# A change to a kernel

A Trainium2 kernel in raw Bass. Each change is traced through the code before it is run; then its result is given, and at the end why.

## The inputs

The reference program's inputs, by name, type and shape:

~~~text
dense_ctx: float32 [512, 16]
ids: int32 [512, 26]
tbl_0: float32 [1000, 32]
tbl_1: float32 [125000, 32]
tbl_2: float32 [12500, 32]
tbl_3: float32 [125000, 32]
tbl_4: float32 [1250, 32]
tbl_5: float32 [125000, 32]
tbl_6: float32 [12500, 32]
tbl_7: float32 [1250, 32]
tbl_8: float32 [125000, 32]
tbl_9: float32 [1000, 32]
tbl_10: float32 [125000, 32]
tbl_11: float32 [12500, 32]
tbl_12: float32 [1000, 32]
tbl_13: float32 [125000, 32]
tbl_14: float32 [1250, 32]
tbl_15: float32 [1000, 32]
tbl_16: float32 [125000, 32]
tbl_17: float32 [12500, 32]
tbl_18: float32 [1000, 32]
tbl_19: float32 [12500, 32]
tbl_20: float32 [1000, 32]
tbl_21: float32 [1000, 32]
tbl_22: float32 [1250, 32]
tbl_23: float32 [1000, 32]
tbl_24: float32 [1000, 32]
tbl_25: float32 [1000, 32]
W_top1: float32 [272, 512]
b_top1: float32 [512]
W_top2: float32 [512, 256]
b_top2: float32 [256]
W_top3: float32 [256, 1]
L0_rec_W1: float32 [128, 26, 26]
L0_rec_b1: float32 [128]
L0_rec_W2: float32 [128, 128, 26]
L0_rec_b2: float32 [128]
~~~

## The kernel

This version passes the check below.

~~~python
import concourse.bass as bass
from concourse import mybir
from concourse.alu_op_type import AluOpType as ALU
from contextlib import ExitStack
FIELDS, K, BATCH, HID = 26, 32, 512, 128
CHUNK = 128
CHUNKS = BATCH // CHUNK
QUADS = 4
GROUPS = CHUNK // QUADS
STARTS, SIZES = (0, 10, 18), (10, 8, 8)
D, E, F = 0, 1, 2
PARTS = (E, F, D)
ND, NE, NF = SIZES
TRI = [n * (n + 1) // 2 for n in SIZES]
ROWS_AT = (0, TRI[0], TRI[0] + TRI[1])
ONE = sum(TRI)
NY = ONE + 1
NEF = NE * NF
NX = NEF + NE + NF
CY = FIELDS + 1
CX = ND + 1
PCOLS = NY + NX
CROSS = NEF + ND * (NE + NF)
MROWS = CROSS // 2
DEEP = ND // 2
RCOLS = NY + CROSS
WRAP = tuple(n // 2 - 1 for n in SIZES)
EMB_AT = (0, ND + WRAP[0], ND + NE + WRAP[0] + WRAP[1])
EMB_COLS = FIELDS + sum(WRAP)
YB, XB = 4, 8
U1, U2 = 512, 256
def shift_row(part, s):
    n = SIZES[part]
    return ROWS_AT[part] + (s * n if s <= n // 2 else (n - s) * n + s)
def tower_kernel(nc, dense_t, ids, tables, w_top1, b_top1, w_top2, b_top2, w_top3, w1, b1, w2t, b2, out):
    f32, i32 = mybir.dt.float32, mybir.dt.int32
    ACT = mybir.ActivationFunctionType
    assert NY == 128 and NEF == 64 and NE == NF and CROSS == NE * (ND + NF) + NF * ND and ND % 2 == 0
    with ExitStack() as ctx:
        def sb(name, shape, dt=f32):
            return ctx.enter_context(nc.sbuf_tensor(name, shape, dt))
        def sem(name):
            return ctx.enter_context(nc.semaphore(name))
        def view(t, offset, dims, at=0, parts=128):
            row = 1
            for n in t.shape[1:]:
                row *= n
            return bass.AP(t, at * row + offset, [[row, parts]] + [list(d) for d in dims])
        ids_all = sb("ids_all", [128, CHUNKS, FIELDS], i32)
        rows = sb("rows", [128, FIELDS, K])
        emb = sb("emb", [128, GROUPS, EMB_COLS])
        blk = sb("blk", [128, GROUPS, QUADS, CY])
        prod = sb("prod", [128, GROUPS, PCOLS])
        t_y = sb("t_y", [NY, CY, CHUNK])
        t_x = sb("t_x", [128, 1 + DEEP, CHUNK])
        t_f = sb("t_f", [128, ND, CHUNK])
        w1_raw = sb("w1_raw", [128, FIELDS, FIELDS])
        wq = sb("wq", [128, FIELDS, FIELDS])
        w2 = sb("w2", [128, FIELDS, HID])
        wq_y = sb("wq_y", [128, NY])
        wq_cross = sb("wq_cross", [128, 3, CROSS])
        r = sb("r", [128, FIELDS, RCOLS])
        s_x = sb("s_x", [128, ND, NEF])
        v_y = sb("v_y", [NY, FIELDS, HID])
        v_x = sb("v_x", [2 * NEF, DEEP, HID])
        u_y = sb("u_y", [NY, HID])
        u_m = sb("u_m", [MROWS, 2, HID])
        m_x = sb("m_x", [MROWS, 2, CHUNK])
        ident = sb("ident", [128, 128])
        b2_col = sb("b2_col", [128, 1])
        kb2 = sb("kb2", [128, 1])
        z = sb("z", [128, 2, CHUNK])
        dense = sb("dense", [16, BATCH])
        wt1 = sb("wt1", [128, 2, U1])
        wt1d = sb("wt1d", [16, U1])
        bt1 = sb("bt1", [128, U1 // 128])
        wt2 = sb("wt2", [128, U1 // 128, U2])
        bt2 = sb("bt2", [128, U2 // 128])
        wt3 = sb("wt3", [128, U2 // 128])
        h1 = sb("h1", [128, U1 // 128, CHUNK])
        h2 = sb("h2", [128, U2 // 128, CHUNK])
        y = sb("y", [1, BATCH])
        bank = [ctx.enter_context(nc.psum_tensor(f"bank{n}", [128, 512], f32)) for n in range(8)]
        ps_y, ps_x = bank[0:2], bank[2:4]
        ps_z = bank[4:6]
        ps_h1 = (bank[6], bank[7], bank[4], bank[5])
        ps_h2, ps_out = (bank[6], bank[7]), bank[4]
        ids_loaded, w1_loaded, w2_loaded, b1_loaded = sem("ids_loaded"), sem("w1_loaded"), sem("w2_loaded"), sem("b1_loaded")
        mlp_loaded, b2_loaded = sem("mlp_loaded"), sem("b2_loaded")
        rows_in = [sem(f"rows_in{p}") for p in range(3)]
        rows_used = [sem(f"rows_used{p}") for p in range(3)]
        presets = sem("presets")
        ident_ready = sem("ident_ready")
        dve_done = sem("dve_done")
        wq_ready = sem("wq_ready")
        cross_mm, cross_out = sem("cross_mm"), sem("cross_out")
        cross_added = sem("cross_added")
        turned, turned_out = sem("turned"), sem("turned_out")
        kb2_ready = sem("kb2_ready")
        pairs_ready = sem("pairs_ready")
        blk_copied = sem("blk_copied")
        prod_ready = sem("prod_ready")
        y_mm, x_mm = sem("y_mm"), sem("x_mm")
        y_out, x_out = sem("y_out"), sem("x_out")
        z2_mm, z1_mm, z2_out, z1_out = sem("z2_mm"), sem("z1_mm"), sem("z2_out"), sem("z1_out")
        m_moved = sem("m_moved")
        h1_mm, h1_out, h2_mm, h2_out = sem("h1_mm"), sem("h1_out"), sem("h2_mm"), sem("h2_out")
        out_mm, out_out, stored = sem("out_mm"), sem("out_out"), sem("stored")
        NYB, NXB = GROUPS // YB, GROUPS // XB
        TURN_U = [("uy", 0, 1), ("um", 0, 2)]
        TURN_V = [("vy", n, min(4, FIELDS - n)) for n in range(0, FIELDS, 4)] + [("vx", n, min(4, DEEP - n)) for n in range(0, DEEP, 4)]
        U1T, U2T = U1 // 128, U2 // 128
        M_LOADS = (1 + ND) * 16
        CROSS_BANKS = 6
        TURN_BANKS = (6, 7) + (5, 4, 6, 7, 0, 1, 2, 3, 4)
        GATED = 5
        block = ctx.enter_context(nc.Block())
        @block.sync
        def _(sp):
            sp.dma_start(ids_all[:, :, :], ids.rearrange("(c p) f -> p c f", p=CHUNK)).then_inc(ids_loaded, 16)
            sp.dma_start(w1_raw[:, :, :], w1).then_inc(w1_loaded, 16)
            half = FIELDS // 2
            sp.dma_start(w2[:, 0:half, :], w2t[:, 0:half, :]).then_inc(w2_loaded, 16)
            sp.dma_start(w2[:, half:, :], w2t[:, half:, :]).then_inc(w2_loaded, 16)
            sp.dma_start(wt1[:, :, :], w_top1[0:2 * HID, :].rearrange("(t p) n -> p t n", p=128)).then_inc(mlp_loaded, 16)
            sp.dma_start(wt1d[:, :], w_top1[2 * HID:, :]).then_inc(mlp_loaded, 16)
            sp.dma_start(dense[:, :], dense_t).then_inc(mlp_loaded, 16)
            sp.dma_start(wt2[:, :, :], w_top2.rearrange("(t p) n -> p t n", p=128)).then_inc(mlp_loaded, 16)
            sp.dma_start(bt1[:, :], b_top1).then_inc(mlp_loaded, 16)
            sp.dma_start(bt2[:, :], b_top2).then_inc(mlp_loaded, 16)
            sp.dma_start(wt3[:, :], w_top3).then_inc(mlp_loaded, 16)
            def move_m(c, first):
                sp.wait_ge(x_out, NXB * (c + 1))
                if not first:
                    sp.wait_ge(z1_mm, c)
                sp.dma_start(m_x[0:NEF, 0, :], t_x[NEF:2 * NEF, 0, :]).then_inc(m_moved, 16)
                for j in range(ND):
                    n, row = divmod(NEF + j * (NE + NF), MROWS)
                    sp.dma_start(m_x[row:row + NE + NF, n, :], t_f[NEF:NX, j, :]).then_inc(m_moved, 16)
            move_m(0, True)
            with sp.Fori(1, CHUNKS) as c:
                move_m(c, False)
            sp.wait_ge(out_out, CHUNKS)
            sp.dma_start(out, y[:, :]).then_inc(stored, 16)
            sp.wait_ge(stored, 16)
        MLP_LOADS = 7 * 16
        @block.gpsimd
        def _(pool):
            pool.memset(ident[:, :], 0.0).then_inc(ident_ready, 1)
            pool.wait_ge(ident_ready, 1)
            pool.affine_select(out=ident[:, :], in_=ident[:, :], compare_op=ALU.not_equal, fill=1.0, base=0,
                               pattern=[[-1, 128]], channel_multiplier=1).then_inc(ident_ready, 1)
            pool.wait_ge(ids_loaded, 16)
            for c in range(CHUNKS):
                for p in PARTS:
                    if c > 0:
                        pool.wait_ge(rows_used[p], c)
                    for f in range(STARTS[p], STARTS[p] + SIZES[p]):
                        pool.indirect_dma_start(
                            rows[:, f, :], None, tables[f],
                            bass.IndirectOffsetOnAxis(ap=ids_all[:, c, f:f + 1], axis=0)).then_inc(rows_in[p], 16)
        def diagonal(part, s):
            return view(wq, STARTS[part] * (FIELDS + 1) + s, [(FIELDS + 1, SIZES[part] - s)])
        def blk_views(p, q):
            here = slice(32 * q, 32 * q + 32)
            return (blk[here, :, q, 1 + STARTS[p]:1 + STARTS[p] + SIZES[p]],
                    emb[here, :, EMB_AT[p]:EMB_AT[p] + SIZES[p]])
        @block.vector
        def _(dve):
            steps = [0]
            def settle(instruction):
                steps[0] += 1
                instruction.then_inc(dve_done, 1)
                dve.wait_ge(dve_done, steps[0])
            dve.wait_ge(w1_loaded, 16)
            settle(dve.tensor_tensor(wq[:, :, :], w1_raw[:, :, :], w1_raw[:, :, :].rearrange("p a b -> p b a"), ALU.add))
            settle(dve.tensor_copy(view(wq, 0, [(FIELDS + 1, FIELDS)]), view(w1_raw, 0, [(FIELDS + 1, FIELDS)])))
            d0, e0, f0 = STARTS
            for p in range(3):
                for s in range(SIZES[p]):
                    at = shift_row(p, s)
                    dve.tensor_copy(wq_y[:, at:at + SIZES[p] - s], diagonal(p, s))
            def block_of(out_t, offset, a0, na, c0, nc_):
                step = nc_
                if isinstance(offset, tuple):
                    offset, step = offset
                return dve.tensor_copy(view(out_t, offset, [(step, na), (1, nc_)]), wq[:, a0:a0 + na, c0:c0 + nc_])
            block_of(wq_cross, 0, e0, NE, f0, NF)
            block_of(wq_cross, NEF, d0, ND, e0, NE + NF)
            block_of(wq_cross, (CROSS, ND + NF), e0, NE, d0, ND)
            block_of(wq_cross, (CROSS + ND, ND + NF), e0, NE, f0, NF)
            block_of(wq_cross, CROSS + NE * (ND + NF), f0, NF, d0, ND)
            block_of(wq_cross, 2 * CROSS, f0, NF, d0, ND + NE)
            block_of(wq_cross, 2 * CROSS + NF * (ND + NE), e0, NE, d0, ND).then_inc(wq_ready, 1)
            settle(dve.memset(blk[:, :, :, :], 0.0))
            for q in range(QUADS):
                dve.memset(blk[32 * q:32 * q + 32, :, q, 0:1], 1.0)
            dve.memset(prod[:, :, ONE:ONE + 1], 1.0).then_inc(presets, 1)
            def products(c, first):
                for p in PARTS:
                    at, size = STARTS[p], SIZES[p]
                    dve.wait_ge(rows_in[p], 16 * size * (c + 1))
                    col = EMB_AT[p]
                    if not first:
                        dve.wait_ge(blk_copied, 2 * c)
                    dve.transpose(emb[:, :, col + size:col + size + WRAP[p]].rearrange("p g f -> p f g"),
                                  rows[:, at:at + WRAP[p], :])
                    dve.transpose(emb[:, :, col:col + size].rearrange("p g f -> p f g"),
                                  rows[:, at:at + size, :]).then_inc(rows_used[p], 1)
                    dve.wait_ge(rows_used[p], c + 1)
                    if p == PARTS[0] and not first:
                        dve.wait_ge(x_mm, NXB * c)
                    if p == D:
                        for q in range(QUADS):
                            dve.tensor_copy(*blk_views(p, q))
                    n, rows_at, gs = size, ROWS_AT[p], (EMB_COLS, GROUPS)
                    shifts = (n + 1) // 2
                    last = dve.tensor_tensor(view(prod, rows_at, [(PCOLS, GROUPS), (n, shifts), (1, n)]),
                                             view(emb, col, [gs, (0, shifts), (1, n)]),
                                             view(emb, col, [gs, (1, shifts), (1, n)]), ALU.mult)
                    if n % 2 == 0:
                        last = dve.tensor_tensor(prod[:, :, rows_at + n * shifts:rows_at + n * shifts + n // 2],
                                                 emb[:, :, col:col + n // 2], emb[:, :, col + n // 2:col + n], ALU.mult)
                    if p == F:
                        dve.tensor_tensor(view(prod, NY, [(PCOLS, GROUPS), (NF, NE), (1, NF)]),
                                          view(emb, EMB_AT[E], [gs, (1, NE), (0, NF)]),
                                          view(emb, EMB_AT[F], [gs, (0, NE), (1, NF)]), ALU.mult)
                        last = dve.tensor_copy(view(prod, NY + NEF, [(PCOLS, GROUPS), (NE, 2), (1, NE)]),
                                               view(emb, EMB_AT[E], [gs, (EMB_AT[F] - EMB_AT[E], 2), (1, NE)]))
                        last.then_inc(pairs_ready, 1)
                last.then_inc(prod_ready, 1)
            products(0, True)
            dve.wait_ge(cross_out, FIELDS)
            other, single = NY, NY + NEF
            wide = ND + NE
            def add_cross(which):
                for s in range(which, ND):
                    rows_at = shift_row(D, s)
                    dst = view(r, e0 * RCOLS + rows_at, [(1, ND - s), (RCOLS, NE + NF)])
                    src = single + ((s * RCOLS) if which == 0 else s * (NE + NF))
                    dve.tensor_tensor(dst, dst, view(r, src, [(RCOLS + NE + NF, ND - s), (1, NE + NF)]), ALU.add)
                part_row = ROWS_AT[F] - ROWS_AT[E]
                part_src = NE * RCOLS
                for s in range(which, NE):
                    rows_at, n = shift_row(E, s), NE - s
                    src = e0 * RCOLS + other + ((s * RCOLS) if which == 0 else s * wide)
                    dst = view(r, rows_at, [(part_row, 2), (1, n), (RCOLS, ND)])
                    dve.tensor_tensor(dst, dst, view(r, src, [(part_src, 2), (RCOLS + wide, n), (1, ND)]), ALU.add)
                    dst = view(r, f0 * RCOLS + rows_at, [(part_row - part_src, 2), (1, n), (RCOLS, NE)])
                    dve.tensor_tensor(dst, dst, view(r, src + ND, [(part_src, 2), (RCOLS + wide, n), (1, NE)]), ALU.add)
                dst = view(r, NY, [(NF, NE), (1, NF), (RCOLS, ND)])
                tail = NY + NE * wide
                if which == 0:
                    src = view(r, f0 * RCOLS + tail, [(ND, NE), (RCOLS, NF), (1, ND)])
                else:
                    src = view(r, e0 * RCOLS + tail, [(RCOLS, NE), (ND, NF), (1, ND)])
                sum_t = dst if which == 0 else view(s_x, 0, [(NF, NE), (1, NF), (NEF, ND)])
                return dve.tensor_tensor(sum_t, dst, src, ALU.add)
            settle(add_cross(0))
            add_cross(1).then_inc(cross_added, 1)
            with dve.Fori(1, CHUNKS) as c:
                products(c, False)
        @block.scalar
        def _(act):
            act.dma_start(wq_y[:, ONE:ONE + 1], b1).then_inc(b1_loaded, 16)
            act.dma_start(b2_col[:, :], b2).then_inc(b2_loaded, 16)
            act.wait_ge(b2_loaded, 16)
            act.activation(kb2[:, :], b2_col[:, :], ACT.Copy, scale=float(K)).then_inc(kb2_ready, 1)
            act.wait_ge(kb2_ready, 1)
            def turn_out(turns, first):
                for n, (what, c0, m) in enumerate(turns):
                    dst = {"uy": None, "um": u_m, "vx": v_x, "vy": v_y}[what]
                    src = bank[TURN_BANKS[first + n]]
                    act.wait_ge(turned, first + n + 1)
                    if what == "uy":
                        ins = act.activation(u_y[:, :], src[0:NY, 0:HID], ACT.Copy)
                    else:
                        ins = act.activation(dst[:, c0:c0 + m, :].rearrange("p c h -> p (c h)"),
                                             src[0:dst.shape[0], 0:m * HID], ACT.Copy)
                    ins.then_inc(turned_out, 1)
            def blk_copy(c, first):
                for p in (E, F):
                    act.wait_ge(rows_used[p], c + 1)
                    if not first:
                        act.wait_ge(x_mm, NXB * c)
                    for q in range(QUADS):
                        ins = act.activation(*blk_views(p, q), ACT.Copy)
                    ins.then_inc(blk_copied, 1)
            def t_out(c, between=None):
                for n in range(NYB):
                    if between:
                        between(c - 1, n)
                    act.wait_ge(y_mm, NYB * c + n + 1)
                    act.activation(
                        view(t_y, n * YB, [(32, QUADS), (CHUNK, CY), (1, YB)], parts=NY),
                        view(ps_y[n % 2], 0, [(CY, QUADS), (1, CY), (QUADS * CY, YB)], parts=NY),
                        ACT.Copy).then_inc(y_out, 1)
                    if n % 2 == 1:
                        m = n // 2
                        act.wait_ge(x_mm, NXB * c + m + 1)
                        for dst, first_slot, first_col, step, cols, at, src_at, parts in (
                                (t_x, 0, 0, 2, 1 + DEEP, NEF, 0, NEF),
                                (t_x, 1, 1, 2, DEEP, 0, 0, NEF),
                                (t_f, 0, 1, 1, ND, NEF, NEF, NE + NF)):
                            ins = act.activation(
                                view(dst, first_slot * CHUNK + m * XB, [(32, QUADS), (CHUNK, cols), (1, XB)], at, parts),
                                view(ps_x[m % 2], first_col, [(CX, QUADS), (step, cols), (QUADS * CX, XB)], src_at, parts),
                                ACT.Copy)
                        ins.then_inc(x_out, 1)
            def z_out(c, which, mm, done, bias):
                act.wait_ge(mm, c + 1)
                if bias is None:
                    act.activation(z[:, which, :], ps_z[which][:, 0:CHUNK], ACT.Copy).then_inc(done, 1)
                else:
                    act.activation(z[:, which, :], ps_z[which][:, 0:CHUNK], ACT.Identity, bias=bias).then_inc(done, 1)
            def relu(c, tiles, mm, done, dst, src, bias):
                for t in range(tiles):
                    act.wait_ge(mm, tiles * c + t + 1)
                    act.activation(dst[:, t, :], src[t][:, 0:CHUNK], ACT.Relu,
                                   bias=bias[:, t:t + 1]).then_inc(done, 1)
            def out_copy(c):
                act.wait_ge(out_mm, c + 1)
                act.activation(y[0:1, bass.ts(c, CHUNK)], ps_out[0:1, 0:CHUNK], ACT.Copy).then_inc(out_out, 1)
            def perceptron(c, step):
                if step == 0:
                    relu(c, U1T, h1_mm, h1_out, h1, ps_h1, bt1)
                    relu(c, U2T, h2_mm, h2_out, h2, ps_h2, bt2)
                if step == 2:
                    out_copy(c)
            for c in range(FIELDS):
                act.wait_ge(cross_mm, c + 1)
                act.activation(r[:, c, :], bank[c % CROSS_BANKS][:, 0:RCOLS], ACT.Copy).then_inc(cross_out, 1)
                if c == FIELDS - GATED - 1:
                    turn_out(TURN_U, 0)
                    act.wait_ge(presets, 1)
                    blk_copy(0, True)
            t_out(0)
            turn_out(TURN_V, len(TURN_U))
            blk_copy(1, False)
            act.wait_ge(mlp_loaded, MLP_LOADS)
            z_out(0, 1, z2_mm, z2_out, kb2[:, 0:1])
            z_out(0, 0, z1_mm, z1_out, None)
            with act.Fori(1, CHUNKS - 1) as c:
                t_out(c, perceptron)
                blk_copy(c + 1, False)
                z_out(c, 1, z2_mm, z2_out, kb2[:, 0:1])
                z_out(c, 0, z1_mm, z1_out, None)
            t_out(CHUNKS - 1, perceptron)
            z_out(CHUNKS - 1, 1, z2_mm, z2_out, kb2[:, 0:1])
            z_out(CHUNKS - 1, 0, z1_mm, z1_out, None)
            for step in range(NYB):
                perceptron(CHUNKS - 1, step)
        @block.tensor
        def _(pe):
            part_of = [p for p in range(3) for _ in range(SIZES[p])]
            pe.wait_ge(wq_ready, 1)
            pe.wait_ge(w2_loaded, 32)
            pe.wait_ge(b1_loaded, 16)
            busy = {4: (turned_out, 2), 6: (y_out, NYB), 8: (x_out, NXB), 10: (turned_out, 4)}
            def turn(turns, first):
                for n, (what, c0, m) in enumerate(turns):
                    at = first + n
                    if at in busy:
                        pe.wait_ge(*busy[at])
                    ps = bank[TURN_BANKS[at]]
                    for j in range(m):
                        if what == "uy":
                            src = wq_y[:, :]
                        elif what == "um":
                            src = wq_cross[:, D, j * MROWS:(j + 1) * MROWS]
                        elif what == "vy":
                            src = r[:, c0 + j, 0:NY]
                        else:
                            src = view(s_x, 2 * (c0 + j) * NEF, [(1, 2 * NEF)])
                        ins = pe.transpose(ps[0:{"um": MROWS}.get(what, 128), j * HID:(j + 1) * HID], src, ident[:, :])
                    ins.then_inc(turned, 1)
            def t_matmuls(c, first, between=None):
                pe.wait_ge(prod_ready, c + 1)
                pe.wait_ge(blk_copied, 2 * (c + 1))
                for n in range(NYB):
                    if between:
                        between(c - 1, n)
                    if not first or n >= 2:
                        pe.wait_ge(y_out, NYB * c + n - 1)
                    for j in range(YB):
                        g = n * YB + j
                        ins = pe.matmul(ps_y[n % 2][0:NY, j * QUADS * CY:(j + 1) * QUADS * CY], prod[:, g, 0:NY],
                                        blk[:, g, :, :].rearrange("p q c -> p (q c)"), start=True, stop=True)
                    ins.then_inc(y_mm, 1)
                    if n % 2 == 1:
                        m = n // 2
                        if not first or m >= 2:
                            pe.wait_ge(x_out, NXB * c + m - 1)
                        for j in range(XB):
                            g = m * XB + j
                            ins = pe.matmul(ps_x[m % 2][0:NX, j * QUADS * CX:(j + 1) * QUADS * CX], prod[:, g, NY:],
                                            blk[:, g, :, 0:CX], start=True, stop=True)
                        ins.then_inc(x_mm, 1)
            def z2_matmuls(c, first):
                pe.wait_ge(y_out, NYB * (c + 1))
                if not first:
                    pe.wait_ge(z2_out, c)
                for j in range(FIELDS):
                    if first and j % 4 == 0:
                        pe.wait_ge(turned_out, len(TURN_U) + j // 4 + 1)
                    pe.matmul(ps_z[1][:, 0:CHUNK], v_y[:, j, :], t_y[:, 1 + j, :], start=(j == 0), stop=False)
                pe.wait_ge(x_out, NXB * (c + 1))
                if first:
                    pe.wait_ge(turned_out, len(TURN_U) + len(TURN_V))
                for j in range(DEEP):
                    ins = pe.matmul(ps_z[1][:, 0:CHUNK], v_x[:, j, :], t_x[:, 1 + j, :], start=False, stop=(j == DEEP - 1))
                ins.then_inc(z2_mm, 1)
            def z1_matmuls(c, first):
                if not first:
                    pe.wait_ge(out_out, c)
                pe.matmul(ps_z[0][:, 0:CHUNK], u_y[:, :], t_y[:, 0, :], start=True, stop=False)
                pe.wait_ge(m_moved, M_LOADS * (c + 1))
                for j in range(2):
                    ins = pe.matmul(ps_z[0][:, 0:CHUNK], u_m[:, j, :], m_x[:, j, :], start=False, stop=(j == 1))
                ins.then_inc(z1_mm, 1)
            def mlp1(c):
                pe.wait_ge(z2_out, c + 1)
                for t in range(U1T):
                    ps = ps_h1[t][:, 0:CHUNK]
                    pe.matmul(ps, wt1d[:, t * 128:(t + 1) * 128], dense[:, bass.ts(c, CHUNK)], start=True, stop=False)
                    pe.matmul(ps, wt1[:, 1, t * 128:(t + 1) * 128], z[:, 1, :], start=False, stop=False)
                    if t == 0:
                        pe.wait_ge(z1_out, c + 1)
                    pe.matmul(ps, wt1[:, 0, t * 128:(t + 1) * 128], z[:, 0, :], start=False, stop=True).then_inc(h1_mm, 1)
            def mlp2(c):
                for t in range(U2T):
                    for k in range(U1T):
                        if t == 0:
                            pe.wait_ge(h1_out, U1T * c + k + 1)
                        ins = pe.matmul(ps_h2[t][:, 0:CHUNK], wt2[:, k, t * 128:(t + 1) * 128],
                                        h1[:, k, :], start=(k == 0), stop=(k == U1T - 1))
                    ins.then_inc(h2_mm, 1)
            def mlp3(c):
                for k in range(U2T):
                    pe.wait_ge(h2_out, U2T * c + k + 1)
                    ins = pe.matmul(ps_out[0:1, 0:CHUNK], wt3[:, k:k + 1], h2[:, k, :], start=(k == 0), stop=(k == U2T - 1))
                ins.then_inc(out_mm, 1)
            def perceptron(c, step):
                if step == 1:
                    mlp3(c)
            for c in range(FIELDS):
                if c == FIELDS - GATED:
                    pe.wait_ge(ident_ready, 2)
                    turn(TURN_U, 0)
                    pe.wait_ge(pairs_ready, 1)
                if c >= CROSS_BANKS:
                    pe.wait_ge(cross_out, c - CROSS_BANKS + 1)
                ps = bank[c % CROSS_BANKS]
                pe.matmul(ps[:, 0:NY], w2[:, c, :], wq_y[:, :], start=True, stop=True)
                pe.matmul(ps[:, NY:RCOLS], w2[:, c, :], wq_cross[:, part_of[c], :], start=True, stop=True).then_inc(cross_mm, 1)
            pe.wait_ge(cross_out, FIELDS)
            t_matmuls(0, True)
            pe.wait_ge(cross_added, 1)
            turn(TURN_V, len(TURN_U))
            pe.wait_ge(mlp_loaded, MLP_LOADS)
            z2_matmuls(0, True)
            z1_matmuls(0, True)
            with pe.Fori(1, CHUNKS) as c:
                pe.wait_ge(pairs_ready, c + 1)
                mlp1(c - 1)
                mlp2(c - 1)
                t_matmuls(c, False, perceptron)
                z2_matmuls(c, False)
                z1_matmuls(c, False)
            mlp1(CHUNKS - 1)
            mlp2(CHUNKS - 1)
            mlp3(CHUNKS - 1)
def kernel(**inputs):
    import numpy as np
    import concourse.bacc as bacc
    from concourse.bass_utils import run_bass_kernel_spmd
    nc = bacc.Bacc("TRN2", target_bir_lowering=False, num_devices=1)
    laid_out = {
        "dense_t": np.ascontiguousarray(np.transpose(inputs["dense_ctx"])),
        "ids": np.ascontiguousarray(inputs["ids"]),
        "w_top1": np.ascontiguousarray(inputs["W_top1"]),
        "b_top1": np.ascontiguousarray(np.transpose(np.reshape(inputs["b_top1"], (4, 128)))),
        "w_top2": np.ascontiguousarray(inputs["W_top2"]),
        "b_top2": np.ascontiguousarray(np.transpose(np.reshape(inputs["b_top2"], (2, 128)))),
        "w_top3": np.ascontiguousarray(np.transpose(np.reshape(inputs["W_top3"], (2, 128)))),
        "w1": np.ascontiguousarray(inputs["L0_rec_W1"]),
        "b1": np.ascontiguousarray(np.reshape(inputs["L0_rec_b1"], (128, 1))),
        "w2t": np.ascontiguousarray(np.transpose(inputs["L0_rec_W2"], (1, 2, 0))),
        "b2": np.ascontiguousarray(np.reshape(inputs["L0_rec_b2"], (128, 1))),
    }
    for f in range(FIELDS):
        laid_out[f"tbl_{f}"] = np.ascontiguousarray(inputs[f"tbl_{f}"])
    dram = {name: nc.dram_tensor(name, a.shape, mybir.dt.from_np(a.dtype), kind="ExternalInput").ap()
            for name, a in laid_out.items()}
    out = nc.dram_tensor("scores", (1, BATCH), mybir.dt.float32, kind="ExternalOutput").ap()
    tower_kernel(nc, dram["dense_t"], dram["ids"], [dram[f"tbl_{f}"] for f in range(FIELDS)],
                 dram["w_top1"], dram["b_top1"], dram["w_top2"], dram["b_top2"], dram["w_top3"],
                 dram["w1"], dram["b1"], dram["w2t"], dram["b2"], out)
    result = run_bass_kernel_spmd(nc, [laid_out], core_ids=[0])
    return np.reshape(result.results[0]["scores"], (BATCH, 1))
~~~

## The check

Each version is built for the chip and then run in the instruction-level simulator with its race detector on. The run must end, and the outputs must be finite and agree with the reference within bounds. A version can fail by a data race, a semaphore race, a deadlock, NaN or inf, wrong values, a read of memory that it has not written, or a refusal by the build. The simulator fills memory that was never written with NaN and refuses most reads of bytes that still belong to an earlier tile.

## Change 1, to the kernel above

~~~diff
--- before.py
+++ after.py
@@ -295,8 +295,8 @@
                         view(t_y, n * YB, [(32, QUADS), (CHUNK, CY), (1, YB)], parts=NY),
                         view(ps_y[n % 2], 0, [(CY, QUADS), (1, CY), (QUADS * CY, YB)], parts=NY),
                         ACT.Copy).then_inc(y_out, 1)
-                    if n % 2 == 1:
-                        m = n // 2
+                    if n < NXB:
+                        m = n
                         act.wait_ge(x_mm, NXB * c + m + 1)
                         for dst, first_slot, first_col, step, cols, at, src_at, parts in (
                                 (t_x, 0, 0, 2, 1 + DEEP, NEF, 0, NEF),
@@ -338,16 +338,16 @@
             turn_out(TURN_V, len(TURN_U))
             blk_copy(1, False)
             act.wait_ge(mlp_loaded, MLP_LOADS)
+            z_out(0, 0, z1_mm, z1_out, None)
             z_out(0, 1, z2_mm, z2_out, kb2[:, 0:1])
-            z_out(0, 0, z1_mm, z1_out, None)
             with act.Fori(1, CHUNKS - 1) as c:
                 t_out(c, perceptron)
                 blk_copy(c + 1, False)
+                z_out(c, 0, z1_mm, z1_out, None)
                 z_out(c, 1, z2_mm, z2_out, kb2[:, 0:1])
-                z_out(c, 0, z1_mm, z1_out, None)
             t_out(CHUNKS - 1, perceptron)
+            z_out(CHUNKS - 1, 0, z1_mm, z1_out, None)
             z_out(CHUNKS - 1, 1, z2_mm, z2_out, kb2[:, 0:1])
-            z_out(CHUNKS - 1, 0, z1_mm, z1_out, None)
             for step in range(NYB):
                 perceptron(CHUNKS - 1, step)
         @block.tensor
@@ -387,8 +387,8 @@
                         ins = pe.matmul(ps_y[n % 2][0:NY, j * QUADS * CY:(j + 1) * QUADS * CY], prod[:, g, 0:NY],
                                         blk[:, g, :, :].rearrange("p q c -> p (q c)"), start=True, stop=True)
                     ins.then_inc(y_mm, 1)
-                    if n % 2 == 1:
-                        m = n // 2
+                    if n < NXB:
+                        m = n
                         if not first or m >= 2:
                             pe.wait_ge(x_out, NXB * c + m - 1)
                         for j in range(XB):
@@ -396,7 +396,7 @@
                             ins = pe.matmul(ps_x[m % 2][0:NX, j * QUADS * CX:(j + 1) * QUADS * CX], prod[:, g, NY:],
                                             blk[:, g, :, 0:CX], start=True, stop=True)
                         ins.then_inc(x_mm, 1)
-            def z2_matmuls(c, first):
+            def z_matmuls(c, first):
                 pe.wait_ge(y_out, NYB * (c + 1))
                 if not first:
                     pe.wait_ge(z2_out, c)
@@ -404,13 +404,6 @@
                     if first and j % 4 == 0:
                         pe.wait_ge(turned_out, len(TURN_U) + j // 4 + 1)
                     pe.matmul(ps_z[1][:, 0:CHUNK], v_y[:, j, :], t_y[:, 1 + j, :], start=(j == 0), stop=False)
-                pe.wait_ge(x_out, NXB * (c + 1))
-                if first:
-                    pe.wait_ge(turned_out, len(TURN_U) + len(TURN_V))
-                for j in range(DEEP):
-                    ins = pe.matmul(ps_z[1][:, 0:CHUNK], v_x[:, j, :], t_x[:, 1 + j, :], start=False, stop=(j == DEEP - 1))
-                ins.then_inc(z2_mm, 1)
-            def z1_matmuls(c, first):
                 if not first:
                     pe.wait_ge(out_out, c)
                 pe.matmul(ps_z[0][:, 0:CHUNK], u_y[:, :], t_y[:, 0, :], start=True, stop=False)
@@ -418,15 +411,24 @@
                 for j in range(2):
                     ins = pe.matmul(ps_z[0][:, 0:CHUNK], u_m[:, j, :], m_x[:, j, :], start=False, stop=(j == 1))
                 ins.then_inc(z1_mm, 1)
+                pe.wait_ge(x_out, NXB * (c + 1))
+                if first:
+                    pe.wait_ge(turned_out, len(TURN_U) + len(TURN_V))
+                for j in range(DEEP):
+                    ins = pe.matmul(ps_z[1][:, 0:CHUNK], v_x[:, j, :], t_x[:, 1 + j, :], start=False, stop=(j == DEEP - 1))
+                ins.then_inc(z2_mm, 1)
             def mlp1(c):
-                pe.wait_ge(z2_out, c + 1)
-                for t in range(U1T):
-                    ps = ps_h1[t][:, 0:CHUNK]
-                    pe.matmul(ps, wt1d[:, t * 128:(t + 1) * 128], dense[:, bass.ts(c, CHUNK)], start=True, stop=False)
-                    pe.matmul(ps, wt1[:, 1, t * 128:(t + 1) * 128], z[:, 1, :], start=False, stop=False)
-                    if t == 0:
-                        pe.wait_ge(z1_out, c + 1)
-                    pe.matmul(ps, wt1[:, 0, t * 128:(t + 1) * 128], z[:, 0, :], start=False, stop=True).then_inc(h1_mm, 1)
+                pe.wait_ge(z1_out, c + 1)
+                for tiles in (range(2), range(2, U1T)):
+                    for t in tiles:
+                        ps = ps_h1[t][:, 0:CHUNK]
+                        pe.matmul(ps, wt1d[:, t * 128:(t + 1) * 128], dense[:, bass.ts(c, CHUNK)], start=True, stop=False)
+                        pe.matmul(ps, wt1[:, 0, t * 128:(t + 1) * 128], z[:, 0, :], start=False, stop=False)
+                    if tiles[0] == 0:
+                        pe.wait_ge(z2_out, c + 1)
+                    for t in tiles:
+                        pe.matmul(ps_h1[t][:, 0:CHUNK], wt1[:, 1, t * 128:(t + 1) * 128], z[:, 1, :],
+                                  start=False, stop=True).then_inc(h1_mm, 1)
             def mlp2(c):
                 for t in range(U2T):
                     for k in range(U1T):
@@ -458,15 +460,13 @@
             pe.wait_ge(cross_added, 1)
             turn(TURN_V, len(TURN_U))
             pe.wait_ge(mlp_loaded, MLP_LOADS)
-            z2_matmuls(0, True)
-            z1_matmuls(0, True)
+            z_matmuls(0, True)
             with pe.Fori(1, CHUNKS) as c:
                 pe.wait_ge(pairs_ready, c + 1)
                 mlp1(c - 1)
                 mlp2(c - 1)
                 t_matmuls(c, False, perceptron)
-                z2_matmuls(c, False)
-                z1_matmuls(c, False)
+                z_matmuls(c, False)
             mlp1(CHUNKS - 1)
             mlp2(CHUNKS - 1)
             mlp3(CHUNKS - 1)
~~~

### Trace

1. The hunks, in order.
 - ACT `t_out`: `if n < NXB: m = n` replaces the odd-n test. It touches t_x, t_f, banks 2/3, x_mm and x_out.
 - ACT tail: the z1 copy now precedes the z2 copy (z, banks 4/5, z1_out, z2_out).
 - PE `t_matmuls`: x group m follows y group m for n = 0..3 (prod, blk, banks 2/3, x_mm).
 - PE `z_matmuls`: merges the two z functions. The order is v_y matmuls (bank 5), then z1 (bank 4), then the waits on x_out and turned_out, then v_x matmuls (bank 5).
 - PE `mlp1`: two pairs of tiles. z[:,0] is used first under z1_out, then z[:,1] under z2_out (banks 6, 7, 4, 5).
 - PE main: calls `z_matmuls`.

2. Counts. GROUPS = 32, NYB = 8, NXB = 4. Both engines run x for n = 0, 1, 2, 3, so x_mm and x_out still rise by 4 per chunk, and t_x and t_f columns m*8 still cover 0..31. On PE, x group m waits `x_out >= 4c + m - 1`, which is the copy that frees bank 2 + m%2 two groups back. For c = 1, m = 0 the wait is 3 (chunk 0's m = 2, same bank); for m = 1 it is 4 (m = 3). The bank reuse closes.

3. Is there a deadlock from the new interleaving? For c >= 1 the PE order is y0, x0, mlp3 (waits h2_out), y1, x1, y2, x2, and so on. ACT does relu h1, relu h2, y0, x0, y1, x1, out_copy, y2. The relus need h1_mm and h2_mm, which PE issues before `t_matmuls`. PE's y2 needs `y_out >= 8c + 1`, which is ACT's y0. No cycle appears.
 In z, z1 waits m_moved. SP needs `x_out >= 4(c+1)` and `z1_mm >= c`, both of which arrive. ACT's z order, z1 then z2, matches PE's. This closes.

4. What else relied on x_mm being last? Earlier, x group 3 followed y group 7 in PE order, so x_mm = 4(c+1) meant every matmul of chunk c had read prod and blk. Now x_mm = 4(c+1) fires after n = 3, while y groups 4..7 (g = 16..31) still have to read `prod[:, g, 0:NY]` and `blk[:, g, :, :]`. Two users wait on x_mm.
 - ACT `blk_copy(c+1)` waits `x_mm >= NXB * (c+1)`. It stands after `t_out(c)`, whose last y copy waited `y_mm >= 8c + 8`. ACT has therefore seen all the y matmuls. This user closes.
 - DVE `products(c)` is followed in the next step.

5. DVE `products(c)`, c >= 1. Its waits are `rows_in[p]`, `blk_copied >= 2*c`, `rows_used[p] >= c + 1` and, for p = E only, `x_mm >= NXB * c`. It then writes prod for all 32 groups with `view(prod, rows_at, [(PCOLS, GROUPS), ...])`, and at D it writes blk through `dve.tensor_copy(*blk_views(p, q))`.
 Trip c = 2: x_mm >= 8 comes after chunk 1's n = 3, when PE still has y groups 4..7 of chunk 1 to do.
 Does another wait cover them? blk_copied = 4 is `blk_copy(1)`, which ACT runs before `t_out(1)`, so it says nothing of those y matmuls. rows_in only follows rows_used and the DMAs. DVE waits on neither y_mm nor y_out. So the E products overwrite `prod[:, 16..31, ...]`, the stationary operand of pending matmuls, with no order. The D copies into blk have the same gap. This is a write-after-read race, present at c = 1, 2 and 3. At c = 1 DVE has run `add_cross` in between, which may delay it, but no semaphore orders the pair.

6. `z_matmuls(0, True)` and bank 4. TURN_V has 7 vy turns and 2 vx turns, so turns number 0..10 with TURN_U. `TURN_BANKS[10]` is 4: the last vx turn (m = 1) puts 128 columns in bank 4. ACT reads them with `src[0:dst.shape[0], 0:m * HID]` and raises turned_out to 11.
 PE's v_y loop waits at j = 0, 4, ..., 24. The last of these is `turned_out >= 2 + 6 + 1` = 9. Next comes `pe.matmul(ps_z[0][:, 0:CHUNK], u_y[:, :], ..., start=True, stop=False)`, and ps_z[0] is bank 4. The wait for turned_out = 11 now stands after z1, where before it came ahead of any z write to bank 4.

7. Does anything else order that write after ACT's eleventh copy? `pe.wait_ge(out_out, c)` is skipped for first. m_moved comes after the u_y matmul, and it hangs on x_out, which ACT raised in `t_out(0)` before `turn_out(TURN_V, ...)`. mlp_loaded concerns loads only. `y_out >= 8` is also earlier than the turns.
 So nothing orders them. After turned_out = 9, ACT still has turn 9 (a 512-column copy from bank 3) and turn 10 to do, while PE has only the j = 24 and j = 25 matmuls before writing bank 4. The write very likely lands before or during ACT's read, which would also spoil v_x. The Trainium skill's PSUM page says that a TensorE write and a ScalarE read of the same bank and quadrant at once raise a collision, since the hardware does not arbitrate. This fault lies in chunk 0, ahead of step 5's.

8. Interleaved accumulation. The z2 group stays open in bank 5 while z1 runs in bank 4. By the PSUM page a start clears bits only in its own bank, so neither disturbs the other. In `mlp1` tiles 0 and 1 are open together in banks 6 and 7. Tile 2 (bank 4) follows z1_out, and tile 3 (bank 5) comes after the z2_out wait placed in the first pair. The earlier h2 reads of banks 6 and 7 were waited for by `mlp3` through h2_out. This closes.

9. Reuse of t_x, t_f, t_y, m_x and z. ACT's next `t_out` comes after its waits for both z1_mm and z2_mm, so the z matmuls have read t_y, t_x and m_x. The DMA reads of t_x and t_f ended before z1 passed m_moved. SP's rewrite of m_x waits z1_mm = c. `z_out(c)` overwrites z only after PE's chunk-c z groups, which follow `mlp1(c-1)` in PE order. These close.

10. Weighing. Two faults of one kind remain. Bank 4 in chunk 0 is met first, PE writing what ACT has yet to read. From c = 1 on, DVE overwrites prod and blk under y groups 4..7, because x_mm no longer marks the end of the chunk's matmuls. Neither pair has an ordering wait on any schedule. Wrong values could follow, but the detector should report the unordered pair first. The forecast is a data race.

Verdict before the run: it fails with a data race (chance of passing: 3 in 100).

### Result

The version failed with a data race.

~~~text
RaceCondition: Single-core race (core 0)
WRITE(prod) without proper synchronization with prior op READ(prod) which is PE instruction #104, but this WRITE is only synchronized with PE instructions through #103.
Prior Instruction I-1070 :  PE Matmult wait:S[y_out]>=3 out=[dt.float32@bank0_set:[[512, 128], [1, 108]]] in=[dt.float32@blk_set+1728:[[3456, 128], [1, 108]], dt.float32@prod_set+3328:[[6656, 128], [1, 128]]] start_tensor_calc=True stop_tensor_calc=True tile_size=(128, 128) tile_position=(0, 0) 
Current Instruction I-574 : DVE TensorTensor wait:S[x_mm]>=R[DVE_tmp_571] out=[dt.float32@prod_set+55:[[6656, 128], [208, 32], [1, 32]]] in=[dt.float32@emb_set+14:[[1152, 128], [36, 32], [0, 4], [1, 8]], dt.float32@emb_set+14:[[1152, 128], [36, 32], [1, 4], [1, 8]]] op=AluOpType.mult 
~~~

## Trying a fix

Step 5 found the reported fault: DVE I-574 waits on `x_mm`, while PE #104 reads prod+3328 = 16 * 208, group 16, under `y_out` >= 3, n = 4. Only `y_mm` >= 8c ends the chunk. Steps 6 and 7 found bank 4's missing wait, mended too.

~~~diff
--- before.py
+++ after.py
@@ -210,5 +210,5 @@
                     dve.wait_ge(rows_used[p], c + 1)
                     if p == PARTS[0] and not first:
-                        dve.wait_ge(x_mm, NXB * c)
+                        dve.wait_ge(y_mm, NYB * c)
                     if p == D:
                         for q in range(QUADS):
@@ -407,4 +407,6 @@
                 if not first:
                     pe.wait_ge(out_out, c)
+                else:
+                    pe.wait_ge(turned_out, len(TURN_U) + len(TURN_V))
                 pe.matmul(ps_z[0][:, 0:CHUNK], u_y[:, :], t_y[:, 0, :], start=True, stop=False)
                 pe.wait_ge(m_moved, M_LOADS * (c + 1))
@@ -413,6 +415,4 @@
                 ins.then_inc(z1_mm, 1)
                 pe.wait_ge(x_out, NXB * (c + 1))
-                if first:
-                    pe.wait_ge(turned_out, len(TURN_U) + len(TURN_V))
                 for j in range(DEEP):
                     ins = pe.matmul(ps_z[1][:, 0:CHUNK], v_x[:, j, :], t_x[:, 1 + j, :], start=False, stop=(j == DEEP - 1))
~~~

`y_mm` = 8c comes from y group 7, behind every y and x matmul of the chunk in PE order, so prod and blk are free. `turned_out` = 11 now precedes the first z write to bank 4 and still precedes v_x. Neither wait closes a cycle: `t_matmuls(c - 1)` needs nothing of `products(c)`, and all turns are issued before `z_matmuls`. The remaining risk is an overlooked pair in the new interleaving. Chance of passing: 92 in 100.

The patched version passed the check.

The run confirms that the patched lines leave nothing the check reports, and it was not run on a chip. The patch cures both faults; as both went in together, the bank 4 hunk is not proven alone. "Only `y_mm` >= 8c" is false: `y_out` >= 8c follows y group 7 too and would also serve. Given up are DVE's E products beside y groups 4..7 and an earlier first z1 matmul.

## Why change 1 failed

A wait covers only work up to the instruction that raises it, as the code and the message show. Before the change, x group 3 followed y group 7, and `turned_out` 11 preceded every z write to bank 4: the next writer of a bank and quadrant must be ordered after the earlier reads of it by other engines. A chip is exposed to both; the Trainium skill's architecture page calls unsynced access to one memory a real hazard. Wrong values on a chip were not run.

The trace in hindsight. The forecast was right, and step 5 decided it.

Step 7 is false in "ahead of step 5's", and step 10 in "Bank 4 in chunk 0 is met first": the detector stopped on prod. In the code DVE enters `products` for c = 1 right after raising `cross_added`, while PE must still do nine turns, wait for the loads and issue the `v_y` matmuls before its `u_y` matmul writes bank 4.

The bank 4 fault itself holds in the code, where the last count waited for is 9 of 11 turns, though no message shows it. The patched version lacks it.

Step 4 is false in "Two users wait on `x_mm`": the x copies in ACT's `t_out` wait on it too, each for its own group. They do not rely on its marking the end of the chunk, so the forecast stands.

To carry over. When matmul groups that raise a semaphore are moved earlier on PE, check every other engine's wait on it: does the increment that it needs still follow every read of the buffers that engine then overwrites, or does another wait cover those reads, as `y_mm` does for ACT's `blk_copy`? When a wait is moved later, check every read and write that it used to precede.
